# Decoder layer with decayed attention, context cross-attention and routed experts

A Trainium2 kernel in raw Bass, and a series of changes to it. Each change is traced through the code, then its result is given.

`passes` runs `body` for `i` from 0 to `B + 1`: the front half works on batch `i` (self-attention with decay), the back half on batch `i - 1` (context attention and routing), and the expert units on batch `i - 2`, except that pass `B` also runs the first `EARLY` units of the last batch. SP issues most of the DMA loads and all the stores, PE does the products and transposes into PSUM banks, ACT and DVE evacuate those banks, and Pool does side arithmetic such as the reciprocal square roots. Large products use F32R operands split into a high and a low part, and `split_product` accumulates three of the four cross terms. Dependences between engines go through named semaphores that the producing instruction, or a later one on its engine, increments and the consumer awaits with a constant threshold or one computed from counters such as `i`, the tile `t` and the unit `u`. `keep_clock` issues extra matmuls of `ident` with constants into a spare bank to keep PE busy.

## The inputs

The reference program's inputs, by name, type and shape:

~~~text
x: float32 [4, 256, 256]
ctx_512: float32 [4, 256, 64]
L0_attn_Wq: float32 [256, 256]
L0_attn_Wk: float32 [256, 256]
L0_attn_Wv: float32 [256, 256]
L0_attn_Wo: float32 [256, 256]
L0_attn_rms_w: float32 [256]
L0_xattn_W_k: float32 [64, 64]
L0_xattn_b_k: float32 [64]
L0_xattn_ln_gamma: float32 [256]
L0_xattn_ln_beta: float32 [256]
L0_ffn_Wr: float32 [256, 8]
L0_ffn_We: float32 [8, 256, 256]
L0_ffn_be: float32 [8, 256]
~~~

## The kernel

This version passes the check below. Parts that the changes do not touch are left out, as marked.

~~~python
from contextlib import ExitStack
import numpy as np
import concourse.bass as bass
from concourse import mybir
F32 = mybir.dt.float32
F32R = mybir.dt.float32r
U32 = mybir.dt.uint32
ALU = mybir.AluOpType
ACT = mybir.ActivationFunctionType
AX_X = mybir.AxisListType.X
P = 128
B, T, D = 4, 256, 256
TILES = T // P
KC = D // P
H, DH = 16, 16
GROUPS = H * DH // P
PAIRS = 4
QUADS = H // 4
ROT = DH // 4
DC = 64
E, TOP = 8, 2
UNITS = TILES * E // 2
EARLY = 6
LN_EPS, RMS_EPS, SIM_EPS = 1e-5, 1e-5, 1e-6
SIM_SCALE = T ** -0.5
FRONT_STEPS, BACK_STEPS = 2, 16
C_IDENT = 0
C_COS = C_IDENT + P
C_SIN = C_COS + TILES * ROT
C_KDEC = C_SIN + TILES * 2 * ROT
C_QDEC = C_KDEC + H
C_PICK = C_QDEC + GROUPS * P
C_BLOCK = C_PICK + 4
C_IOTA = C_BLOCK + P
C_ALL = C_IOTA + E
# ... lines 36 to 60 left out
    def __init__(self, each):
        self.each, self.n, self.i = each, 0, 0
    def begin(self, i):
        self.i, self.n = i, 0
    def tick(self):
        self.n += 1
        return 1
    def now(self):
        return self.i * self.each + self.n
def decoder_layer(nc, x, ctx, wq, wk, wv, wo, rms_w, w_k, b_k, ln_gamma, ln_beta, wr, we, be,
                  consts, decay, out):
    with ExitStack() as stack:
        def sb(name, shape, dt=F32):
            return stack.enter_context(nc.sbuf_tensor(name, shape, dt))
        def sem(name):
            return stack.enter_context(nc.semaphore(name))
# ... lines 77 to 97 left out
        xin = sb("xin", [P, TILES, D])
        xres = sb("xres", [P, TILES, D])
        cin = sb("cin", [P, TILES, DC])
        ctxT = sb("ctxT", [DC, T])
        kvT = sb("kvT", [TILES * DC, T])
        kv = sb("kv", [P, TILES, DC])
        stats = [sb(f"stats{n}", [P, TILES, 6]) for n in range(4)]
        mv = [sb(f"mv{n}", [P, TILES, 2]) for n in range(4)]
        ve = [sb(f"ve{n}", [P, TILES]) for n in range(4)]
        rs = [sb(f"rs{n}", [P, TILES]) for n in range(4)]
        norm = [sb(f"norm{n}", [P, TILES, D]) for n in range(3)]
        h1T = [sb(f"h1T_{n}", [P, KC, T], F32R) for n in ("hi", "lo")]
        qk = sb("qk", [P, TILES, 2 * D])
        rot_a = sb("rot_a", [P, TILES, 2 * H, 2, ROT])
        rot_b = sb("rot_b", [P, TILES, 2 * H, 2, ROT])
        vpad = sb("vpad", [P, TILES, H, 2 * DH])
        qx = sb("qx", [P, TILES, GROUPS, 4, P])
        kT = sb("kT", [P, TILES, GROUPS, P])
        kd = sb("kd", [P, D])
        qd = sb("qd", [P, GROUPS, P])
        state = sb("state", [P, GROUPS, P])
        probs = sb("probs", [P, TILES, H, P])
        attT = sb("attT", [P, TILES, GROUPS, P])
        sqT = sb("sqT", [P, TILES, GROUPS, P])
        rms_ve = sb("rms_ve", [P, TILES])
# ... lines 123 to 153 left out
        bank = [stack.enter_context(nc.psum_tensor(f"bank{n}", [P, 512], F32)) for n in range(6)]
        ebank = [stack.enter_context(nc.psum_tensor(f"ebank{n}", [P, 512], F32)) for n in range(2)]
        def is_last(b):
            return isinstance(b, int) and b == B - 1
        def biases_after(b):
            return 8 if isinstance(b, int) and b >= B - 2 else 12
        def expert_bank(b, u):
            if isinstance(b, int) and b == B - 2 and u >= EARLY:
                return bank[5 if u == 6 else 0]
            return bank[u] if 2 <= u < (EARLY if is_last(b) else 4) else ebank[(u + 1) % 2]
# ... lines 164 to 202 left out
        def passes(eng, body):
            body(0, True, False, False)
            body(1, True, True, False)
            with eng.Fori(2, B) as i:
                body(i, True, True, True)
            body(B, False, True, True)
            body(B + 1, False, False, True)
        @block.sync
        def _(sp):
            def load_x(i):
                sp.dma_start(xin[:], x[i].rearrange("(t p) d -> p t d", p=P)).then_inc(s_x, 16)
            load_x(0)
            for n, w in enumerate((wq, wk, wv)):
                sp.dma_start(w_qkv[:, :, n * D:(n + 1) * D], w.rearrange("(c p) n -> p c n", p=P)).then_inc(s_wqkv[n], 16)
            for t in range(TILES):
                sp.dma_start(b_ctx[t * DC:(t + 1) * DC], b_k.rearrange("(p a) -> p a", a=1)).then_inc(s_bx, 16)
# ... lines 219 to 231 left out
            def body(i, front, back, experts):
                if front and back:
                    sp.wait_ge(s_norm[0], TILES * i)
                    sp.wait_ge(s_xres, i)
                    load_x(i)
                    sp.wait_ge(s_c_ps, 3 * (i - 1) + 1)
                    sp.dma_start(cin[:], ctx[i].rearrange("(t p) d -> p t d", p=P)).then_inc(s_ctx, 16)
                if experts:
                    b = i - 2
                    for t, done in ((0, s_st0), (1, s_st1)):
                        sp.wait_ge(s_exd, TILES * E * (b + 1) - 1 + t)
                        sp.dma_start(out[b].rearrange("(t p) d -> p t d", p=P)[:, t, :], outb[:, t, :]).then_inc(done, 16)
# ... lines 244 to 247 left out
        def _(pool):
            nc.gpsimd.memset(nhalf[:], -0.5).then_inc(s_const, 1)
            nc.gpsimd.memset(onescol[:], 1.0).then_inc(s_const, 1)
            nc.gpsimd.memset(vpad[:], 0.0).then_inc(s_const, 1)
            nc.gpsimd.memset(b_e[:], 0.0).then_inc(s_const, 1)
            nc.gpsimd.memset(gate_s[:].bitcast(F32), 0.0).then_inc(s_const, 1)
            pool.wait_ge(s_const, 5)
            def rsqrt(dst, src, i, ready, done, each=1):
                pool.wait_ge(ready, each * (i + 1))
                nc.gpsimd.tensor_tensor(dst[:], src[:], nhalf[:], ALU.pow).then_inc(done, 1)
            def body(i, front, back, experts):
                if back:
                    rsqrt(rs[1], ve[1], i - 1, s_var[1], s_rstd[1])
# ... lines 261 to 268 left out
                for t in range(TILES if front else 0):
                    pool.wait_ge(s_qk, TILES * i + t + 1)
                    v = qk[:, t, :].rearrange("p (h a r) -> p h a r", a=2, r=DH // 2)
                    for a in range(2):
                        at = C_SIN + (t * 2 + a) * ROT
                        sin = cst[:, at:at + ROT].unsqueeze(1).to_broadcast([P, 2 * H, ROT])
                        nc.gpsimd.tensor_tensor(rot_b[:, t, :, a, :], v[:, :, 1 - a, 0:ROT], sin,
                                                ALU.mult).then_inc(s_rb, 1)
                if front:
                    pool.wait_ge(s_rot, TILES * i + 1)
                    kdec = cst[:, C_KDEC:C_KDEC + H].unsqueeze(2).to_broadcast([P, H, DH])
                    nc.gpsimd.tensor_tensor(kd[:].rearrange("p (h d) -> p h d", h=H),
                                            qk[:, 0, D:].rearrange("p (h d) -> p h d", h=H), kdec,
                                            ALU.mult).then_inc(s_kd, 1)
                if back:
                    rsqrt(rs[2], ve[2], i - 1, s_var[2], s_rstd[2])
# ... lines 285 to 288 left out
        def _(act):
# ... lines 290 to 296 left out
            def body(i, front, back, experts):
# ... lines 298 to 300 left out
                def high_weights(n):
                    act.wait_ge(s_wqkv[n], 16)
                    act.copy(w_qkv_s[0][:, :, n * D:(n + 1) * D], w_qkv[:, :, n * D:(n + 1) * D]).then_inc(s_wqkv_hi, 1)
                def high_experts(c):
                    act.wait_ge(s_we[c], 16)
                    act.copy(w_e_s[0][:, c], w_e[:, c]).then_inc(s_hi, 1)
                def transposed(n, b, banks, dst):
                    for t in range(TILES):
                        act.wait_ge(s_nT_ps[n], TILES * b + t + 1)
                        act.copy(dst[:, :, t * P:(t + 1) * P],
                                 banks[t][:, 0:D].rearrange("p (c n) -> p c n", c=KC)).then_inc(s_nT[n], 1)
                def queries_keys(t):
                    act.wait_ge(s_qkv_ps, TILES * i + t + 1)
                    act.copy(qk[:, t, :], bank[t][:]).then_inc(s_qk, 1)
                def values(t):
                    vp = vpad[:, t].rearrange("p (k a) n -> p k (a n)", a=2)
                    for a in range(2):
                        o = nc.scalar.copy(vp[:, :, a * 48:a * 48 + DH],
                                           bank[2 + t][:, 0:D].rearrange("p (k a n) -> p k a n", a=2, n=DH)[:, :, a, :])
                    o.then_inc(s_v, 1)
                def normalize_similarities(t):
                    act.activation(z[:, t], sim_banks[t][:, 0:T], ACT.Identity, bias=sim_b[:, t:t + 1],
                                   scale=rs[3][:, t:t + 1]).then_inc(s_z, 1)
                def softmax_exp(t):
                    act.wait_ge(s_nm, TILES * j + t + 1)
                    act.activation(ez[:, t], zb[:, t], ACT.Exp, bias=nmax[:, t:t + 1],
                                   accum_out=esum[:, t:t + 1]).then_inc(s_ez, 1)
                def head_queries(t):
                    act.wait_ge(s_qkT_ps, TILES * i + t + 1)
                    act.copy(kT[:, t], bank[t][:, D:].rearrange("p (g n) -> p g n", g=GROUPS))
                    for k in range(4):
                        o = act.activation(qx[:, t, :, k, :], bank[t][:, 0:D].rearrange("p (g n) -> p g n", g=GROUPS),
                                           ACT.Copy, scale=cst[:, C_PICK + k:C_PICK + k + 1])
                    o.then_inc(s_qkT, 1)
                def attention_out(t):
                    act.wait_ge(s_at_ps, TILES * i + t + 1)
                    src = bank[t][:, 0:D].rearrange("p (g n) -> p g n", g=GROUPS)
                    act.activation(sqT[:, t], src, ACT.Square)
                    act.copy(attT[:, t], src).then_inc(s_at, 1)
                if back:
                    transposed(1, j, bank[4:6], pT)
                if front and not back:
                    high_weights(0)
                if front:
                    transposed(0, i, bank[0:2], h1T[0])
                if front and not back:
                    high_weights(1)
                    high_weights(2)
                    act.wait_ge(s_wctxT_ps, 1)
                    for t in range(TILES):
                        act.copy(w_ctxT[:, t * DC:(t + 1) * DC], bank[4][0:DC, 0:DC]).then_inc(s_wctxT, 1)
                if back:
                    act.wait_ge(s_pk_ps, i)
                    act.activation(pkvT[:], pkv_bank[:, 0:P], ACT.Copy, scale=SIM_SCALE).then_inc(s_pk, 1)
                if front:
                    act.wait_ge(s_c_ps, 3 * i + 1)
                    act.copy(ctxT[:], bank[5][0:DC, 0:T]).then_inc(s_c, 1)
                    act.wait_ge(s_x, 16 * (i + 1))
                    if back:
# ... lines 360 to 365 left out
                if front:
# ... lines 367 to 369 left out
                    if not back:
                        act.wait_ge(s_bx, 32)
                    act.activation(kvT[:], bank[5][:, 0:T], ACT.Identity, bias=b_ctx[:]).then_inc(s_c, 1)
                if back:
                    softmax_exp(0)
# ... lines 375 to 379 left out
                if front:
                    values(1)
                    act.wait_ge(s_c_ps, 3 * i + 3)
                    act.copy(kv[:], bank[5][:, 0:TILES * DC].rearrange("p (t d) -> p t d", t=TILES)).then_inc(s_c, 1)
                    head_queries(1)
                if front and not back:
                    act.wait_ge(s_be, 48)
                    act.copy(b_e_s[:], b_e[:]).then_inc(s_be_hi, 1)
                    act.wait_ge(s_wr, 16)
                    act.copy(w_r_s[:, :, 0, :], w_r[:]).then_inc(s_hi, 1)
                    high_experts(0)
                if back:
# ... lines 392 to 410 left out
        def _(dve):
            vf, vb = Count(FRONT_STEPS), Count(BACK_STEPS)
            def ln_stats(n, src, ready):
                for t in range(TILES):
                    nc.vector.bn_stats(stats[n][:, t, :], src(t))
                dve.drain()
                for t in range(TILES):
                    nc.vector.bn_aggr(mv[n][:, t, :], stats[n][:, t, :])
                dve.drain()
                nc.vector.tensor_scalar(ve[n][:], mv[n][:, :, 1], SIM_EPS if n == 3 else LN_EPS, None,
                                        ALU.add).then_inc(ready, 1)
            def ln_apply(n, src, b):
                dve.wait_ge(s_rstd[n], b + 1)
                for t in range(TILES):
                    nc.vector.tensor_scalar(norm[n][:, t, :], src[:, t, :], mv[n][:, t, 0:1], rs[n][:, t:t + 1],
                                            ALU.subtract, ALU.mult).then_inc(s_norm[n], 1)
            def low_parts(n, b, banks, dst):
                for t in range(TILES):
                    dve.wait_ge(s_nT[n], TILES * b + t + 1)
                    cols = slice(t * P, (t + 1) * P)
                    nc.vector.tensor_tensor(dst[1][:, :, cols], banks[t][:, 0:D].rearrange("p (c n) -> p c n", c=KC),
                                            dst[0][:, :, cols].bitcast(F32), ALU.subtract).then_inc(s_nT_lo[n], 1)
            def add_units(b, q):
                for n in range(4 * q, 4 * q + 4):
# ... lines 435 to 442 left out
                    if last and not (isinstance(b, int) and b == 0):
                        dve.wait_ge(s_st0 if t == 0 else s_st1, 16 * b)
                    if e:
                        dve.wait_ge(s_exd, TILES * E * b + n - 1)
# ... lines 447 to 451 left out
            def body(i, front, back, experts):
# ... lines 453 to 457 left out
                def low_weights(n):
                    dve.wait_ge(s_wqkv_hi, n + 1)
                    nc.vector.tensor_tensor(w_qkv_s[1][:, :, n * D:(n + 1) * D], w_qkv[:, :, n * D:(n + 1) * D],
                                            w_qkv_s[0][:, :, n * D:(n + 1) * D].bitcast(F32),
                                            ALU.subtract).then_inc(s_wqkv_lo, 1)
                def low_experts(q):
                    if not (front and back) or experts:
                        return
                    cols = slice(2 * q * D, 2 * (q + 1) * D)
                    dve.wait_ge(s_hi, 1 + KC)
                    for c in range(KC):
                        nc.vector.tensor_tensor(w_e_s[1][:, c, cols], w_e[:, c, cols], w_e_s[0][:, c, cols].bitcast(F32),
                                                ALU.subtract).then_inc(s_lo, 1)
                def rotate(t):
                    dve.wait_ge(s_qk, TILES * i + t + 1)
                    rows = qk[:, t, :].rearrange("p (h r) -> p h r", r=DH // 2)[:, :, 0:ROT]
                    cos = cst[:, C_COS + t * ROT:C_COS + (t + 1) * ROT].unsqueeze(1).to_broadcast([P, 4 * H, ROT])
                    ra = rot_a[:, t].rearrange("p h a r -> p (h a) r")
                    rb = rot_b[:, t].rearrange("p h a r -> p (h a) r")
                    nc.vector.tensor_tensor(ra, rows, cos, ALU.mult).then_inc(v_front, vf.tick())
                    dve.wait_ge(v_front, vf.now())
                    dve.wait_ge(s_rb, 2 * (TILES * i + t + 1))
                    nc.vector.tensor_tensor(rows, ra, rb, ALU.add).then_inc(s_rot, 1)
                def softmax_input(t):
                    dve.wait_ge(s_z, TILES * j + t + 1)
                    nc.vector.tensor_tensor(zg[:, t], z[:, t], gam[:], ALU.mult)
                    dve.drain()
                    nc.vector.tensor_tensor_reduce(out=zb[:, t], in0=zg[:, t], in1=bet[:], scale=1.0,
                                                   scalar=-3.0e38, op0=ALU.add, op1=ALU.max,
                                                   accum_out=zmax[:, t:t + 1]).then_inc(v_back, vb.tick())
                    dve.wait_ge(v_back, vb.now())
                    nc.vector.tensor_scalar(nmax[:, t:t + 1], zmax[:, t:t + 1], -1.0, None,
                                            ALU.mult).then_inc(s_nm, 1)
                def residual2(t):
                    dve.wait_ge(s_ez, TILES * j + t + 1)
                    nc.vector.reciprocal(rsum[:, t:t + 1], esum[:, t:t + 1]).then_inc(v_back, vb.tick())
                    dve.wait_ge(v_back, vb.now())
                    nc.vector.scalar_tensor_tensor(out=x2[:, t, :], in0=ez[:, t], scalar=rsum[:, t:t + 1],
                                                   in1=x1[:, t, :], op0=ALU.mult, op1=ALU.add).then_inc(s_x2, 1)
                def decay_scores(t):
                    for n in range(QUADS):
                        dve.wait_ge(s_sc_ps, QUADS * (TILES * i + t) + n + 1)
                        nc.vector.tensor_tensor(probs[:, t, 4 * n:4 * n + 4, :],
                                                bank[2 + n][:].rearrange("p (h n) -> p h n", h=4),
                                                dec[:, 4 * n:4 * n + 4, :], ALU.mult).then_inc(s_sc, 1)
                def route():
                    dve.wait_ge(s_lg, i)
                    lgp = ln3_banks[0][:, 0:TILES * 2 * E].rearrange("p (t n e) -> p t e n", n=2, e=E)
                    nc.vector.tensor_reduce(lg[:], lgp, AX_X, ALU.add).then_inc(s_lg_read, 1)
                    dve.drain()
                    for t in range(TILES):
                        nc.vector.max(top[:, t, :], lg[:, t, :]).then_inc(v_back, vb.tick())
                    dve.wait_ge(v_back, vb.now())
                    nc.vector.tensor_tensor(gdiff[:], top[:, :, 1], top[:, :, 0], ALU.subtract).then_inc(s_gd, 1)
                    for t in range(TILES):
                        nc.vector.max_index(idx[:, t, :], top[:, t, :], lg[:, t, :]).then_inc(v_back, vb.tick())
                    dve.wait_ge(v_back, vb.now())
                    nc.vector.tensor_copy(idxf[:], idx[:, :, 0:TOP]).then_inc(v_back, vb.tick())
                    dve.wait_ge(v_back, vb.now())
                    iota = cst[:, C_IOTA:C_IOTA + E].unsqueeze(1).to_broadcast([P, TILES, E])
                    for k in range(TOP):
                        nc.vector.tensor_tensor(onehot[:, k], iota, idxf[:, :, k:k + 1].to_broadcast([P, TILES, E]),
                                                ALU.is_equal)
                    dve.wait_ge(s_ge, i)
                    nc.vector.tensor_scalar(gden[:], gexp[:], 1.0, None, ALU.add).then_inc(v_back, vb.tick())
                    dve.wait_ge(v_back, vb.now())
                    nc.vector.reciprocal(gw[:, 0, :], gden[:]).then_inc(v_back, vb.tick())
                    dve.wait_ge(v_back, vb.now())
                    nc.vector.tensor_tensor(gw[:, 1, :], gexp[:], gw[:, 0, :], ALU.mult).then_inc(v_back, vb.tick())
                    dve.wait_ge(v_back, vb.now())
                    for k in range(TOP):
                        nc.vector.tensor_tensor(gpart[:, k], onehot[:, k],
                                                gw[:, k, :].unsqueeze(2).to_broadcast([P, TILES, E]),
                                                ALU.mult).then_inc(v_back, vb.tick())
                    dve.wait_ge(v_back, vb.now())
                    nc.vector.tensor_tensor(gate[:], gpart[:, 0], gpart[:, 1], ALU.add).then_inc(s_gate, 1)
                    dve.wait_ge(s_gate, i)
                    nc.vector.tensor_copy(gate_s[:, :, 0:E], gate[:]).then_inc(v_back, vb.tick())
                    nc.vector.tensor_copy(gate_s[:, :, 64:64 + E], gate[:]).then_inc(v_back, vb.tick())
                    dve.wait_ge(v_back, vb.now())
                    nc.vector.tensor_tensor(gate_s[:, :, 32:32 + E], gate[:], gate_s[:, :, 0:E].bitcast(F32),
                                            ALU.subtract).then_inc(s_gate_s, 1)
                def late(steady=None, last=None):
                    q = steady if front else last
                    if experts and q is not None:
                        add_units(i - 2, q)
# ... lines 544 to 546 left out
                    return
                if back:
                    dve.wait_ge(s_x1, TILES * i)
                    ln_stats(1, lambda t: x1[:, t, :], s_var[1])
                if front:
                    dve.wait_ge(s_x, 16 * (i + 1))
                    ln_stats(0, lambda t: xin[:, t, :], s_var[0])
                if back:
                    ln_apply(1, x1, j)
                late(steady=0, last=0)
                if front:
                    ln_apply(0, xin, i)
                low_experts(0)
                late(steady=1)
                late(steady=2)
                if front and not back:
                    low_weights(0)
                if front:
                    low_parts(0, i, bank[0:2], h1T)
                if front and not back:
                    low_weights(1)
                    low_weights(2)
                    dve.wait_ge(s_cst, 16)
                late(last=1)
                if back:
                    dve.wait_ge(s_sim, i)
                    ln_stats(3, lambda t: sim_banks[t][:, 0:T], s_sv)
                    low_experts(1)
                    dve.wait_ge(s_sr, i)
                    nc.vector.scalar_tensor_tensor(out=sim_b[:], in0=mv[3][:, :, 0], scalar=-1.0, in1=rs[3][:],
                                                   op0=ALU.mult, op1=ALU.mult).then_inc(s_sb, 1)
                late(last=2)
                if back:
                    softmax_input(0)
                if front:
                    rotate(0)
                if back:
                    softmax_input(1)
                    residual2(0)
                if front:
# ... lines 587 to 596 left out
                if front:
                    if not back:
                        dve.wait_ge(s_wo, 16 * (1 + KC))
                        for c in range(KC):
                            nc.vector.tensor_scalar(w_o[:, c, :], w_o[:, c, :], rms_col[:, c:c + 1], None,
                                                    ALU.mult).then_inc(s_wo_scaled, 1)
                        dve.wait_ge(s_dec, 16)
                    decay_scores(0)
                    dve.wait_ge(s_qkT, TILES * i + 2)
                    if back:
                        dve.wait_ge(s_at_ps, TILES * i)
                    nc.vector.tensor_tensor(qd[:], bank[1][:, 0:D].rearrange("p (g n) -> p g n", g=GROUPS),
                                            cst[:, C_QDEC:C_QDEC + D].rearrange("p (g n) -> p g n", g=GROUPS),
                                            ALU.mult).then_inc(s_qd, 1)
                if back:
                    low_parts(2, j, ln3_banks, h3T)
                if front:
                    dve.wait_ge(s_st_ps, i + 1)
                    nc.vector.tensor_tensor(state[:], bank[0][:, 0:D].rearrange("p (g n) -> p g n", g=GROUPS),
                                            cst[:, C_BLOCK:C_BLOCK + P].unsqueeze(1).to_broadcast([P, GROUPS, P]),
                                            ALU.mult).then_inc(s_st, 1)
                if front:
                    decay_scores(1)
                if back:
                    route()
                if front and not back:
                    dve.wait_ge(s_be_hi, 1)
                    nc.vector.tensor_tensor(b_e_s[64:96], b_e[64:96], b_e_s[64:96].bitcast(F32), ALU.subtract).then_inc(s_be_lo, 1)
                    dve.wait_ge(s_hi, 1)
                    nc.vector.tensor_tensor(w_r_s[:, :, 1, :], w_r[:], w_r_s[:, :, 0, :].bitcast(F32), ALU.subtract).then_inc(s_lo, 1)
                    dve.wait_ge(s_gb, 32)
                if front:
                    for t in range(TILES):
                        dve.wait_ge(s_ss, TILES * i + t + 1)
                        nc.vector.tensor_scalar(rms_ve[:, t:t + 1], bank[4 + t][:, 0:1], 1.0 / D, RMS_EPS,
                                                ALU.mult, ALU.add).then_inc(s_rms_var, 1)
                    low_experts(3)
                    dve.wait_ge(s_rms_rstd, i + 1)
                    dve.wait_ge(s_xres, i + 1)
                    for t in range(TILES):
                        dve.wait_ge(s_y, TILES * i + t + 1)
                        nc.vector.scalar_tensor_tensor(out=x1[:, t, :], in0=bank[2 + t][:, 0:D],
                                                       scalar=rms_rs[:, t:t + 1], in1=xres[:, t, :],
                                                       op0=ALU.mult, op1=ALU.add).then_inc(s_x1, 1)
                assert (not front or vf.n == vf.each) and (not back or vb.n == vb.each), (vf.n, vb.n)
            passes(dve, body)
        @block.tensor
        def _(pe):
            pe.wait_ge(s_cst, 16)
            def split_product(dst, a, b, a_cols, b_cols):
                parts = [(0, 0), (1, 0), (0, 1)]
                for n, (ka, kb) in enumerate(parts):
                    for c in range(KC):
                        mm = pe.matmul(dst, a[ka][:, c, a_cols], b[kb][:, c, b_cols],
                                       start=(n == 0 and c == 0), stop=(n == 2 and c == KC - 1))
                return mm
            def keep_clock(n, dst, cols=512):
                for _ in range(n):
                    pe.matmul(dst[:, 0:cols], ident, cst[:, 0:cols], start=True, stop=True)
            def transposes(n, b, banks):
                for t in range(TILES):
                    pe.wait_ge(s_norm[n], TILES * b + t + 1)
                    for c in range(KC):
                        mm = pe.transpose(banks[t][:, c * P:(c + 1) * P], norm[n][:, t, c * P:(c + 1) * P], ident)
                    mm.then_inc(s_nT_ps[n], 1)
            def body(i, front, back, experts):
                j = i - 1
# ... lines 664 to 666 left out
                def expert_unit(b, u):
                    q, t = divmod(u, TILES)
                    if is_last(b):
                        if u < 2:
                            pe.wait_ge(s_exd, TILES * E * (b - 1) + 8 + 3 + t)
                        elif u == 2:
                            pe.wait_ge(s_lg_read, b + 1)
                        elif u >= EARLY:
                            pe.wait_ge(s_exd, TILES * E * b + 3 + t)
                    elif u == 1:
                        pe.wait_ge(s_lg_read, b + 1)
                    elif u in (2, 3):
                        pe.wait_ge(s_x1, TILES * (b + 1) + t + 1)
                    elif isinstance(b, int) and b == B - 2 and u >= EARLY:
                        pass
                    elif u >= 4:
                        pe.wait_ge(s_exd, TILES * E * b + (0 if u < 6 else 8) + 3 + t)
                    split_product(expert_bank(b, u)[:], h3T, w_e_s, slice(t * P, (t + 1) * P),
                                  slice(2 * q * D, 2 * (q + 1) * D)).then_inc(s_ex, 1)
                def qkv(t):
                    pe.wait_ge(s_nT_lo[0], TILES * i + t + 1)
                    cols = slice(t * P, (t + 1) * P)
                    split_product(bank[t][:], h1T, w_qkv_s, cols, slice(0, 2 * D))
                    if first and t == 0:
                        pe.wait_ge(s_wqkv_lo, 3)
                    if t == 0:
                        pe.wait_ge(s_c, 3 * i + 1)
                    elif back:
                        pe.wait_ge(s_z, TILES * i)
                    split_product(bank[2 + t][:, 0:D], h1T, w_qkv_s, cols, slice(2 * D, 3 * D)).then_inc(s_qkv_ps, 1)
                def scores(t):
                    pe.wait_ge(s_v, TILES * (i + 1))
                    pe.wait_ge(s_qkT, TILES * i + t + 1)
                    for g in range(GROUPS):
                        for half in range(2):
                            n = 2 * g + half
                            if t > 0:
                                pe.wait_ge(s_sc, QUADS * (TILES * i + t - 1) + n + 1)
                            rows = slice(64 * half, 64 * half + 64)
                            pe.matmul(bank[2 + n][:], kT[rows, t, g, :], qx[rows, t, g, :, :],
                                      start=True, stop=True).then_inc(s_sc_ps, 1)
                def state_product():
                    pe.wait_ge(s_kd, i + 1)
                    for g in range(GROUPS):
                        vg = vpad[:, 0].rearrange("p (k a) n -> p k (a n)", a=2)[:, g * PAIRS:(g + 1) * PAIRS]
                        vg = vg.rearrange("p k (u n) -> p k u n", n=DH)[:, :, 0:4:3, :]
                        mm = pe.matmul(bank[0][:, g * P:(g + 1) * P], kd[:, g * P:(g + 1) * P], vg,
                                       start=True, stop=True)
                    mm.then_inc(s_st_ps, 1)
                def attend(t):
                    if t == 0:
                        pe.wait_ge(s_st, i + 1)
                    else:
                        pe.wait_ge(s_qd, i + 1)
                    for g in range(GROUPS):
                        for par in range(2):
                            for q in range(PAIRS):
                                h = g * 8 + q * 2 + par
                                if h % 4 == 0:
                                    pe.wait_ge(s_sc, QUADS * (TILES * i + t) + h // 4 + 1)
                                mm = pe.matmul(bank[t][32 * q:32 * q + 32, g * P:(g + 1) * P], vpad[:, t, h, :],
                                               probs[:, t, h, :],
                                               start=(par == 0), stop=(par == 1 and t == 0))
                        if t == 1:
                            for q in range(PAIRS):
                                mm = pe.matmul(bank[t][32 * q:32 * q + 32, g * P:(g + 1) * P],
                                               state[:, g, 32 * q:32 * q + 32], qd[:, g, :], start=False, stop=True)
                    mm.then_inc(s_at_ps, 1)
                def project(t):
                    pe.wait_ge(s_at, TILES * i + t + 1)
                    for g in range(GROUPS):
                        mm = pe.matmul(bank[4 + t][:, 0:1], sqT[:, t, g, :], onescol[:],
                                       start=(g == 0), stop=(g == GROUPS - 1))
                    mm.then_inc(s_ss, 1)
                    for g in range(GROUPS):
                        mm = pe.matmul(bank[2 + t][:, 0:D], attT[:, t, g, :], w_o[:, g, :],
                                       start=(g == 0), stop=(g == GROUPS - 1))
                    mm.then_inc(s_y, 1)
                def late(steady=(), last=()):
                    for u in (steady if front else last) if experts else ():
                        if back or u >= EARLY:
                            expert_unit(i - 2, u)
                if front and back and not experts:
                    keep_clock(3, ebank[0])
                if experts:
                    pe.wait_ge(s_lo, 1 + KC * E // 2)
                late(steady=(0, 1, 2, 3, 4), last=(0, 1))
                if back:
                    transposes(1, j, bank[4:6])
                late(steady=(5,), last=(2,))
                if front:
                    if experts:
                        pe.wait_ge(s_gb_sb, i - 1)
                    pe.wait_ge(s_ctx, 16 * (i + 1))
                    transposes(0, i, bank[0:2])
                if back:
                    if experts and front:
                        pe.wait_ge(s_exd, TILES * E * (i - 2) + 7)
                    pe.wait_ge(s_c, 3 * i)
                    pe.wait_ge(s_nT[1], TILES * i)
                    for c in range(TILES):
                        for t in range(TILES):
                            mm = pe.matmul(pkv_bank[t * DC:(t + 1) * DC, 0:P], kv[:, c, :], pT[:, c, t * P:(t + 1) * P],
                                           start=(c == 0), stop=(c == TILES - 1))
                    mm.then_inc(s_pk_ps, 1)
                late(last=(3,))
                if front:
                    for t in range(TILES):
                        mm = pe.transpose(bank[5][0:DC, t * P:(t + 1) * P], cin[:, t, :], ident)
                    mm.then_inc(s_c_ps, 1)
                if first:
                    pe.wait_ge(s_wx, 16)
                    pe.transpose(bank[4][0:DC, 0:DC], w_ctx[:], ident[0:DC, 0:DC]).then_inc(s_wctxT_ps, 1)
                if back:
                    if experts and front:
                        pe.wait_ge(s_exd, TILES * E * (i - 2) + 8)
                    pe.wait_ge(s_pk, i)
                    for t in range(TILES):
                        half = slice(t * DC, (t + 1) * DC)
                        mm = pe.matmul(sim_banks[t][:, 0:T], pkvT[half, :], kvT[half, :], start=True, stop=True)
                    mm.then_inc(s_sim, 1)
                if first:
                    keep_clock(1, ebank[0])
                late(steady=(6,), last=(4, 5, 6, 7))
                if back and not front:
                    pe.wait_ge(s_exd, TILES * E * (i - 2) + 8)
                    keep_clock(6, bank[2])
                if front:
                    if first:
                        pe.wait_ge(s_wqkv_lo, 2)
                    qkv(0)
                    if first:
                        pe.wait_ge(s_wctxT, TILES)
                    pe.matmul(bank[5][:, 0:T], w_ctxT[:], ctxT[:], start=True, stop=True).then_inc(s_c_ps, 1)
                    qkv(1)
                    for t in range(TILES):
                        if t == 0:
                            pe.wait_ge(s_c, 3 * i + 2)
                        pe.wait_ge(s_rot, TILES * i + t + 1)
                        for b in range(2 * GROUPS):
                            mm = pe.transpose(bank[t][:, b * P:(b + 1) * P], qk[:, t, b * P:(b + 1) * P], ident)
                        mm.then_inc(s_qkT_ps, 1)
                        if t == 0:
                            for c in range(TILES):
                                mm = pe.transpose(bank[5][:, c * DC:(c + 1) * DC], kvT[0:DC, c * P:(c + 1) * P], ident[0:DC, 0:DC])
                            mm.then_inc(s_c_ps, 1)
                            late(steady=(7,))
                            if not experts:
                                keep_clock(2, ebank[0])
                    pe.wait_ge(s_c, 3 * i + 3)
                    scores(0)
                if back:
                    if front and experts:
                        pe.wait_ge(s_exd, TILES * E * j)
                    transposes(2, j, ln3_banks)
                    if not front:
                        pe.wait_ge(s_z, TILES * i)
                        keep_clock(1, bank[1])
                if first:
                    keep_clock(1, ebank[0])
                if front:
                    state_product()
                    scores(1)
                if back:
                    pe.wait_ge(s_lo, 1)
                    for t in range(TILES):
                        pe.wait_ge(s_nT_lo[2], TILES * j + t + 1)
                        for n in range(2):
                            for c in range(KC):
                                w = w_r_s[:, c] if n == 0 else w_r_s[:, c, 0]
                                dst = ln3_banks[0][:, t * 2 * E:(t * 2 + 2 - n) * E]
                                mm = pe.matmul(dst, h3T[n][:, c, t * P:(t + 1) * P], w,
                                               start=(n == 0 and c == 0), stop=(n == 1 and c == KC - 1))
                    mm.then_inc(s_lg, 1)
                if front:
                    attend(0)
                    if first:
                        keep_clock(1, ebank[0], 256)
                    attend(1)
                    pe.wait_ge(s_wo_scaled, KC)
                    project(0)
                elif back:
                    for u in range(3):
                        expert_unit(j, u)
                if back:
                    pe.wait_ge(s_be_lo, 1)
                    if not front:
                        pe.wait_ge(s_exd, TILES * E * j)
                    pe.wait_ge(s_gate_s, i)
                    for t in range(TILES):
                        mm = pe.transpose(bank[0][:, t * P:(t + 1) * P], gate_s[:, t, :].bitcast(F32), ident)
                    mm.then_inc(s_gT_ps, 1)
                if front:
                    project(1)
                elif back:
                    expert_unit(j, 3)
                if back:
                    pe.wait_ge(s_gT, i)
                    for t in range(TILES):
                        mm = pe.matmul(bank[1][:, t * D:(t + 1) * D], gateT[:, t * P:(t + 1) * P], b_e_s[:],
                                       start=True, stop=True)
                    mm.then_inc(s_gb_ps, 1)
                if back and not front:
                    for u in range(4, EARLY):
                        expert_unit(j, u)
            passes(pe, body)
_INS = ["x", "ctx_512", "L0_attn_Wq", "L0_attn_Wk", "L0_attn_Wv", "L0_attn_Wo", "L0_attn_rms_w",
        "L0_xattn_W_k", "L0_xattn_b_k", "L0_xattn_ln_gamma", "L0_xattn_ln_beta",
        "L0_ffn_Wr", "L0_ffn_We", "L0_ffn_be"]
def kernel(**inputs):
# ... lines 877 to 882 left out
    for name, value in named:
        a = np.ascontiguousarray(value)
        arrays[f"in_{name}"] = a
        args.append(nc.dram_tensor(f"in_{name}", a.shape, mybir.dt.from_np(a.dtype), kind="ExternalInput").ap())
    args.append(nc.dram_tensor("out_0", (B, T, D), F32, kind="ExternalOutput").ap())
# ... lines 888 to 891 left out
~~~

## The check

Each version is built for the chip and then run in the instruction-level simulator with its race detector on. The run must end, and the outputs must be finite and agree with the reference within bounds. A version can fail by a data race (a PSUM bank conflict among them), a semaphore race, a deadlock, NaN or inf, wrong values, a read of memory that it has not written, or a refusal by the build. The simulator fills memory that was never written with NaN and refuses most reads of bytes that still belong to an earlier tile.

## Change 1, to the kernel above

~~~diff
--- before.py
+++ after.py
@@ -748,8 +748,6 @@
                             expert_unit(i - 2, u)
                 if front and back and not experts:
                     keep_clock(3, ebank[0])
-                if experts:
-                    pe.wait_ge(s_lo, 1 + KC * E // 2)
                 late(steady=(0, 1, 2, 3, 4), last=(0, 1))
                 if back:
                     transposes(1, j, bank[4:6])
@@ -822,8 +820,6 @@
                     if not front:
                         pe.wait_ge(s_z, TILES * i)
                         keep_clock(1, bank[1])
-                if first:
-                    keep_clock(1, ebank[0])
                 if front:
                     state_product()
                     scores(1)
~~~

The change deletes PE's wait for `s_lo` to reach `1 + KC * E // 2` before the expert units, and drops one `keep_clock` on `ebank[0]` in the first pass. Two things are to be checked: whether units 0 and 1 read `w_e_s[1]` only after the `low_experts` writes of those columns are ordered before PE, and whether every later use of `ebank[0]` is independent of the dropped matmul.

In the pass with `i` = 1, DVE runs `low_experts(0)` and `low_experts(1)`, which fill columns 0 to 511 and 512 to 1023 of `w_e_s[1]`, and later `route()`. That function executes `dve.drain()` before its last instruction brings `s_gate_s` to 1. The Trainium skill (PSUM — Partial Sum Buffer) states that a drain waits for the engine to go fully idle, so those writes have landed. PE passes `pe.wait_ge(s_gate_s, i)` in that same pass, ahead of all its work in pass 2. Units 0 and 1 have `q` = 0 and read columns 0 to 511, so they are ordered.

Units 2 and 3 wait for `s_x1` to reach 3 and 4. Pass 0 supplies 2, and the next increments stand behind `low_experts(3)` in DVE's FIFO queue. Units 4 to 7 follow on PE.

The dropped `keep_clock` carries no increment. Pass 1 rewrites `ebank[0]` with `keep_clock(3, ebank[0])`, and unit 1 opens its 512 columns with `start` set, so nothing accumulates onto the old contents.

Verdict: it passes the check.

Result: the version passed the check.

## Change 2, to the kernel above

~~~diff
--- before.py
+++ after.py
@@ -107,6 +107,7 @@
         rs = [sb(f"rs{n}", [P, TILES]) for n in range(4)]
         norm = [sb(f"norm{n}", [P, TILES, D]) for n in range(3)]
         h1T = [sb(f"h1T_{n}", [P, KC, T], F32R) for n in ("hi", "lo")]
+        h1T_full = sb("h1T_full", [P, KC, T])
         qk = sb("qk", [P, TILES, 2 * D])
         rot_a = sb("rot_a", [P, TILES, 2 * H, 2, ROT])
         rot_b = sb("rot_b", [P, TILES, 2 * H, 2, ROT])
@@ -342,7 +343,7 @@
                 if front and not back:
                     high_weights(0)
                 if front:
-                    transposed(0, i, bank[0:2], h1T[0])
+                    transposed(0, i, bank[0:2], h1T[0] if back else h1T_full)
                 if front and not back:
                     high_weights(1)
                     high_weights(2)
@@ -561,7 +562,7 @@
                 late(steady=2)
                 if front and not back:
                     low_weights(0)
-                if front:
+                if front and back:
                     low_parts(0, i, bank[0:2], h1T)
                 if front and not back:
                     low_weights(1)
@@ -683,12 +684,28 @@
                         pe.wait_ge(s_exd, TILES * E * b + (0 if u < 6 else 8) + 3 + t)
                     split_product(expert_bank(b, u)[:], h3T, w_e_s, slice(t * P, (t + 1) * P),
                                   slice(2 * q * D, 2 * (q + 1) * D)).then_inc(s_ex, 1)
+                def full_product(dst, cols, w_cols):
+                    for c in range(KC):
+                        mm = pe.matmul(dst, h1T_full[:, c, cols], w_qkv[:, c, w_cols], start=(c == 0), stop=(c == KC - 1))
+                    return mm
+                def qkv_first(t):
+                    pe.wait_ge(s_nT[0], TILES * (i + 1) if t == 0 else TILES * i + t + 1)
+                    cols = slice(t * P, (t + 1) * P)
+                    if t == 0:
+                        pe.wait_ge(s_wqkv[0], 16)
+                        pe.wait_ge(s_wqkv[1], 16)
+                    full_product(bank[t][:], cols, slice(0, 2 * D))
+                    if t == 0:
+                        pe.wait_ge(s_wqkv[2], 16)
+                    full_product(bank[2 + t][:, 0:D], cols, slice(2 * D, 3 * D)).then_inc(s_qkv_ps, 1)
                 def qkv(t):
-                    pe.wait_ge(s_nT_lo[0], TILES * i + t + 1)
+                    if first:
+                        return qkv_first(t)
+                    if t == 0:
+                        pe.wait_ge(s_wqkv_lo, 3)
+                    pe.wait_ge(s_nT_lo[0], TILES * (i - 1) + t + 1)
                     cols = slice(t * P, (t + 1) * P)
                     split_product(bank[t][:], h1T, w_qkv_s, cols, slice(0, 2 * D))
-                    if first and t == 0:
-                        pe.wait_ge(s_wqkv_lo, 3)
                     if t == 0:
                         pe.wait_ge(s_c, 3 * i + 1)
                     elif back:
@@ -746,6 +763,9 @@
                     for u in (steady if front else last) if experts else ():
                         if back or u >= EARLY:
                             expert_unit(i - 2, u)
+                if first:
+                    keep_clock(1, ebank[0])
+                    keep_clock(1, ebank[0], 256)
                 if front and back and not experts:
                     keep_clock(3, ebank[0])
                 if experts:
@@ -785,15 +805,11 @@
                         half = slice(t * DC, (t + 1) * DC)
                         mm = pe.matmul(sim_banks[t][:, 0:T], pkvT[half, :], kvT[half, :], start=True, stop=True)
                     mm.then_inc(s_sim, 1)
-                if first:
-                    keep_clock(1, ebank[0])
                 late(steady=(6,), last=(4, 5, 6, 7))
                 if back and not front:
                     pe.wait_ge(s_exd, TILES * E * (i - 2) + 8)
                     keep_clock(6, bank[2])
                 if front:
-                    if first:
-                        pe.wait_ge(s_wqkv_lo, 2)
                     qkv(0)
                     if first:
                         pe.wait_ge(s_wctxT, TILES)
~~~

The change computes the first pass's query, key and value products from `h1T_full` and `w_qkv` in `qkv_first`, leaving `split_product` to later passes. Two things are to be checked: whether the first pass's matmul into `bank[5]` is ordered after ACT's copy of `bank[5]` into `ctxT`, and whether the shifted `s_nT_lo[0]` thresholds match the increments `low_parts` makes in each later pass.

In pass 0, ACT issues two `w_ctxT` copies, which bring `s_wctxT` to 2. Only then does it execute `act.wait_ge(s_c_ps, 3 * i + 1)` and `act.copy(ctxT[:], bank[5][0:DC, 0:T]).then_inc(s_c, 1)`. PE used to await `s_c` at 1 inside `qkv(0)`, but `return qkv_first(t)` now leaves before that line. `qkv_first` awaits `s_nT[0]` at 2, counting ACT copies earlier still, and the three `s_wqkv` DMA counts. The last wait before `pe.matmul(bank[5][:, 0:T], w_ctxT[:], ctxT[:], start=True, stop=True)` is `s_wctxT` at `TILES`, and both increments it counts precede the `ctxT` copy. PE can therefore read `ctxT` while ACT has yet to write it.

The same matmul also overwrites `bank[5]`, which that ACT copy reads; this second fault comes behind the first because a matmul reads its operands before it writes.

`low_parts` now runs under `if front and back`, so pass 1 brings `s_nT_lo[0]` to 1 and 2, exactly `TILES * (i - 1) + t + 1`. That place holds; the read of `ctxT` is the race.

Verdict: it fails with a data race.

Result: the version failed with a data race.

~~~text
RaceCondition: Single-core race (core 0)
READ(ctxT) without proper synchronization with prior op WRITE(ctxT) which is Activation instruction #12, but this READ is only synchronized with Activation instructions through #11.
Prior Instruction I-251 : ACT TensorCopy wait:S[context_step_in_psum]>=1 out=[dt.float32@ctxT_set:[[256, 64], [1, 256]]] in=[dt.float32@bank5_set:[[512, 64], [1, 256]]]  update:S[context_step_on_sbuf]++1
Current Instruction I-1226 :  PE Matmult wait:S[wctxT_ready]>=2 out=[dt.float32@bank5_set:[[512, 128], [1, 256]]] in=[dt.float32@ctxT_set:[[256, 64], [1, 256]], dt.float32@w_ctxT_set:[[128, 64], [1, 128]]] start_tensor_calc=True stop_tensor_calc=True tile_size=(64, 128) tile_position=(0, 0)  update:S[context_step_in_psum]++1
~~~

## Change 3, to the kernel above

~~~diff
--- before.py
+++ after.py
@@ -828,7 +828,7 @@
                     state_product()
                     scores(1)
                 if back:
-                    pe.wait_ge(s_lo, 1)
+                    pe.wait_ge(s_lo, 1 + KC)
                     for t in range(TILES):
                         pe.wait_ge(s_nT_lo[2], TILES * j + t + 1)
                         for n in range(2):
@@ -840,8 +840,6 @@
                     mm.then_inc(s_lg, 1)
                 if front:
                     attend(0)
-                    if first:
-                        keep_clock(1, ebank[0], 256)
                     attend(1)
                     pe.wait_ge(s_wo_scaled, KC)
                     project(0)
~~~

The change raises PE's `s_lo` threshold before the routing matmuls from 1 to `1 + KC`, and removes a 256-column `keep_clock` on `ebank[0]` between `attend(0)` and `attend(1)`. Two things are to be checked: whether DVE can bring `s_lo` to `1 + KC` without needing anything PE issues after that wait, and whether no later use of `ebank[0]` relies on the removed matmul.

`s_lo` receives 1 in pass 0 from the `w_r_s[:, :, 1, :]` subtraction and `KC` = 2 in pass 1 from `low_experts(0)`, so the new threshold of 3 is met once that call has finished. On DVE `low_experts(0)` stands ahead of `low_parts(0, i, bank[0:2], h1T)`. PE's `qkv(0)` in pass 1 waits for `s_nT_lo[0]` to reach `TILES * i + t + 1` = 3, and only that `low_parts` call supplies the third increment, since pass 0 gave 2. The Trainium skill (TensorE: Matmul & The Clock Gate) calls DVE a strict FIFO, so the `low_experts(0)` instructions have already gone ahead when PE gets past `qkv(0)`. The routing matmuls come later on PE, and DVE needs nothing beyond them to reach 3. Later passes find `s_lo` above 3 already.

The removed `keep_clock` wrote 256 columns of `ebank[0]` and incremented no semaphore. `attend(0)` and `attend(1)` write `bank[0]` and `bank[1]`. The next writer of `ebank[0]` is `keep_clock(3, ebank[0])` in pass 1, with `start=True` over 512 columns, and unit 1 later opens the same bank with `start` set.

Verdict: it passes the check.

Result: the version passed the check.

## Change 4, to the kernel above

~~~diff
--- before.py
+++ after.py
@@ -107,6 +107,7 @@
         rs = [sb(f"rs{n}", [P, TILES]) for n in range(4)]
         norm = [sb(f"norm{n}", [P, TILES, D]) for n in range(3)]
         h1T = [sb(f"h1T_{n}", [P, KC, T], F32R) for n in ("hi", "lo")]
+        h1T_full = sb("h1T_full", [P, KC, T])
         qk = sb("qk", [P, TILES, 2 * D])
         rot_a = sb("rot_a", [P, TILES, 2 * H, 2, ROT])
         rot_b = sb("rot_b", [P, TILES, 2 * H, 2, ROT])
@@ -342,7 +343,7 @@
                 if front and not back:
                     high_weights(0)
                 if front:
-                    transposed(0, i, bank[0:2], h1T[0])
+                    transposed(0, i, bank[0:2], h1T[0] if back else h1T_full)
                 if front and not back:
                     high_weights(1)
                     high_weights(2)
@@ -561,7 +562,7 @@
                 late(steady=2)
                 if front and not back:
                     low_weights(0)
-                if front:
+                if front and back:
                     low_parts(0, i, bank[0:2], h1T)
                 if front and not back:
                     low_weights(1)
@@ -683,12 +684,28 @@
                         pe.wait_ge(s_exd, TILES * E * b + (0 if u < 6 else 8) + 3 + t)
                     split_product(expert_bank(b, u)[:], h3T, w_e_s, slice(t * P, (t + 1) * P),
                                   slice(2 * q * D, 2 * (q + 1) * D)).then_inc(s_ex, 1)
+                def full_product(dst, cols, w_cols):
+                    for c in range(KC):
+                        mm = pe.matmul(dst, h1T_full[:, c, cols], w_qkv[:, c, w_cols], start=(c == 0), stop=(c == KC - 1))
+                    return mm
+                def qkv_first(t):
+                    pe.wait_ge(s_nT[0], TILES * (i + 1) if t == 0 else TILES * i + t + 1)
+                    cols = slice(t * P, (t + 1) * P)
+                    if t == 0:
+                        pe.wait_ge(s_wqkv[0], 16)
+                        pe.wait_ge(s_wqkv[1], 16)
+                    full_product(bank[t][:], cols, slice(0, 2 * D))
+                    if t == 0:
+                        pe.wait_ge(s_wqkv[2], 16)
+                    full_product(bank[2 + t][:, 0:D], cols, slice(2 * D, 3 * D)).then_inc(s_qkv_ps, 1)
                 def qkv(t):
-                    pe.wait_ge(s_nT_lo[0], TILES * i + t + 1)
+                    if first:
+                        return qkv_first(t)
+                    if t == 0:
+                        pe.wait_ge(s_wqkv_lo, 3)
+                    pe.wait_ge(s_nT_lo[0], TILES * (i - 1) + t + 1)
                     cols = slice(t * P, (t + 1) * P)
                     split_product(bank[t][:], h1T, w_qkv_s, cols, slice(0, 2 * D))
-                    if first and t == 0:
-                        pe.wait_ge(s_wqkv_lo, 3)
                     if t == 0:
                         pe.wait_ge(s_c, 3 * i + 1)
                     elif back:
@@ -746,6 +763,9 @@
                     for u in (steady if front else last) if experts else ():
                         if back or u >= EARLY:
                             expert_unit(i - 2, u)
+                if first:
+                    keep_clock(1, ebank[0])
+                    keep_clock(1, ebank[0], 256)
                 if front and back and not experts:
                     keep_clock(3, ebank[0])
                 if experts:
@@ -785,17 +805,14 @@
                         half = slice(t * DC, (t + 1) * DC)
                         mm = pe.matmul(sim_banks[t][:, 0:T], pkvT[half, :], kvT[half, :], start=True, stop=True)
                     mm.then_inc(s_sim, 1)
-                if first:
-                    keep_clock(1, ebank[0])
                 late(steady=(6,), last=(4, 5, 6, 7))
                 if back and not front:
                     pe.wait_ge(s_exd, TILES * E * (i - 2) + 8)
                     keep_clock(6, bank[2])
                 if front:
-                    if first:
-                        pe.wait_ge(s_wqkv_lo, 2)
                     qkv(0)
                     if first:
+                        pe.wait_ge(s_c, 1)
                         pe.wait_ge(s_wctxT, TILES)
                     pe.matmul(bank[5][:, 0:T], w_ctxT[:], ctxT[:], start=True, stop=True).then_inc(s_c_ps, 1)
                     qkv(1)
~~~

The change computes the first pass's query, key and value products from `h1T_full` and `w_qkv` in `qkv_first`, and changes several first-pass waits and `keep_clock` calls. Two things are to be checked: whether the `s_c` wait orders the first matmul into `bank[5]` after ACT's copy into `ctxT`, and whether the shifted `s_nT_lo[0]` thresholds match the increments `low_parts` makes in each later pass.

ACT increments `s_c` three times per front pass: for `ctxT`, for `kvT` and for `kv`. The first increment of all belongs to `act.copy(ctxT[:], bank[5][0:DC, 0:T])` in pass 0. PE now executes `pe.wait_ge(s_c, 1)`, with only the `s_wctxT` wait between it and `pe.matmul(bank[5][:, 0:T], w_ctxT[:], ctxT[:], start=True, stop=True)`. That one wait orders both the read of `ctxT` and the overwrite of `bank[5]` after the copy. The copy awaits `s_c_ps` at 1, and PE issued the transposes into `bank[5]` that supply it before `qkv(0)`, so the wait closes no circle.

The `low_parts` call for `h1T` runs only under `if front and back`, adding 2 to `s_nT_lo[0]` in each front pass from 1 on. Pass 1 awaits 1 and 2, pass 2 awaits 3 and 4, which is `TILES * (i - 1) + t + 1`. In pass 0 `qkv_first` awaits `s_nT[0]` at 2, so both ACT copies into `h1T_full` are finished and `bank[0]` and `bank[1]` are free. The waits on `s_wqkv` at 16 cover the raw weights, and `s_wqkv_lo` at 3 covers the split ones later.

Verdict: it passes the check.

Result: the version passed the check.

## Change 5, on top of change 4

~~~diff
--- before.py
+++ after.py
@@ -689,7 +689,7 @@
                         mm = pe.matmul(dst, h1T_full[:, c, cols], w_qkv[:, c, w_cols], start=(c == 0), stop=(c == KC - 1))
                     return mm
                 def qkv_first(t):
-                    pe.wait_ge(s_nT[0], TILES * (i + 1) if t == 0 else TILES * i + t + 1)
+                    pe.wait_ge(s_nT[0], t + 1)
                     cols = slice(t * P, (t + 1) * P)
                     if t == 0:
                         pe.wait_ge(s_wqkv[0], 16)
~~~

The change makes `qkv_first` wait for `s_nT[0]` to reach `t + 1`, so its product for tile 0 waits for one transposed tile instead of both. Two things are to be checked: whether `full_product` for tile 0 reads only the columns of `h1T_full` that ACT's first copy wrote, and whether each overwrite of `bank[t]` follows ACT's read of that bank.

For each tile ACT's `transposed` copies `banks[t][:, 0:D]` into `dst[:, :, t * P:(t + 1) * P]` and increments `s_nT[0]`. In pass 0 the destination is `h1T_full`, so a count of 1 means that columns 0 to 127 are written for both values of `c`. `full_product` for tile 0 reads `h1T_full[:, c, cols]` with `cols` running from 0 to 127 and `c` from 0 to 1. Those are exactly the columns of the first copy. Tile 1 reads columns 128 to 255 and waits for a count of 2, as it did before.

`qkv_first(0)` writes `bank[0]` and `bank[2]`. ACT's only read of `bank[0]` here is the copy that gave count 1. The second copy may still be reading `bank[1]`, a different tensor of 512 fp32 values per partition, which the Trainium skill (PSUM — Partial Sum Buffer) gives as one whole bank. `qkv_first(1)` overwrites `bank[1]` only after count 2, when that copy is complete. PE's transposes of the normalized `x` into these banks precede the products in its own order.

Verdict: it passes the check.

Result: the version passed the check.

## Change 6, on top of change 5

~~~diff
--- before.py
+++ after.py
@@ -839,13 +839,11 @@
                     if not front:
                         pe.wait_ge(s_z, TILES * i)
                         keep_clock(1, bank[1])
-                if first:
-                    keep_clock(1, ebank[0])
                 if front:
                     state_product()
                     scores(1)
                 if back:
-                    pe.wait_ge(s_lo, 1)
+                    pe.wait_ge(s_lo, 1 + KC)
                     for t in range(TILES):
                         pe.wait_ge(s_nT_lo[2], TILES * j + t + 1)
                         for n in range(2):
@@ -857,8 +855,6 @@
                     mm.then_inc(s_lg, 1)
                 if front:
                     attend(0)
-                    if first:
-                        keep_clock(1, ebank[0], 256)
                     attend(1)
                     pe.wait_ge(s_wo_scaled, KC)
                     project(0)
~~~

The change removes two first-pass `keep_clock` calls on `ebank[0]` and raises PE's `s_lo` threshold before the routing matmuls from 1 to `1 + KC`. Two things are to be checked: whether DVE can bring `s_lo` to `1 + KC` without needing anything PE issues after that wait, and whether no later use of `ebank[0]` relies on the removed matmuls.

`s_lo` gains 1 in pass 0 from the `w_r_s[:, :, 1, :]` subtraction and `KC` = 2 from `low_experts(0)` in pass 1, which makes the awaited 3. In the version it starts from, `low_parts(0, i, bank[0:2], h1T)` first runs in pass 1, behind `low_experts(0)` on DVE. PE's `qkv(0)` in pass 1 waits for `s_nT_lo[0]` to reach `TILES * (i - 1) + t + 1` = 1, an increment that only this `low_parts` call supplies. DVE's queue is strict FIFO by the Trainium skill (TensorE: Matmul & The Clock Gate), so the `low_experts(0)` work went ahead of it. PE reaches the routing matmuls after `qkv(0)`, hence the raised wait depends on nothing that PE has still to issue.

Neither removed `keep_clock` increments a semaphore. `state_product`, `scores(1)` and the two `attend` calls write `bank[0]` to `bank[5]`, never `ebank[0]`. Pass 1 begins with `keep_clock(3, ebank[0])`, and unit 1 in pass 2 opens all 512 columns of that bank with `start` set, so both replace the contents.

Verdict: it passes the check.

Result: the version passed the check.

## Change 7, on top of change 5

~~~diff
--- before.py
+++ after.py
@@ -557,12 +557,11 @@
                 late(steady=0, last=0)
                 if front:
                     ln_apply(0, xin, i)
-                low_experts(0)
                 late(steady=1)
                 late(steady=2)
                 if front and not back:
                     low_weights(0)
-                if front and back:
+                if front:
                     low_parts(0, i, bank[0:2], h1T)
                 if front and not back:
                     low_weights(1)
@@ -572,7 +571,6 @@
                 if back:
                     dve.wait_ge(s_sim, i)
                     ln_stats(3, lambda t: sim_banks[t][:, 0:T], s_sv)
-                    low_experts(1)
                     dve.wait_ge(s_sr, i)
                     nc.vector.scalar_tensor_tensor(out=sim_b[:], in0=mv[3][:, :, 0], scalar=-1.0, in1=rs[3][:],
                                                    op0=ALU.mult, op1=ALU.mult).then_inc(s_sb, 1)
~~~

The change removes the `low_experts(0)` and `low_experts(1)` calls and makes DVE run `low_parts` for `h1T` in the first pass too. Two things are to be checked: whether the remaining DVE work fills `w_e_s[1]` and brings `s_lo` to `1 + KC * E // 2`, and whether first-pass `low_parts` reads a written `h1T[0]` and reads `bank[0:2]` before `qkv_first` overwrites them.

`w_e_s[1]` has four column slices, `q` from 0 to 3, each of `2 * D` = 512 columns. PE's threshold `1 + KC * E // 2` is 9: one increment for `w_r_s` and `KC` = 2 for each slice. With slices 0 and 1 dropped, `s_lo` stops at 1 + 2 * 2 = 5, so PE would stick at that wait in pass 2. This fault lies two passes in.

Pass 0 comes first. There `back` is False, and `transposed(0, i, bank[0:2], h1T[0] if back else h1T_full)` sends both of ACT's copies to `h1T_full`. Those copies raise `s_nT[0]` to 1 and 2, which satisfies the wait in `low_parts`. DVE then subtracts `dst[0][:, :, cols].bitcast(F32)`, where `dst[0]` is `h1T[0]`, a buffer ACT first fills in pass 1.

`qkv_first` awaits `s_nT[0]` and the `s_wqkv` DMA counts but not `s_nT_lo[0]`, so PE's overwrite of `bank[t]` is also unordered against DVE's read there. Whichever way that falls, the first `low_parts` instruction of pass 0 already reads `h1T[0]` unwritten.

Verdict: it reads memory that it has not written, or goes out of bounds.

Result: the version read memory that it had not written, or went out of bounds.

~~~text
RuntimeError: Attempt to read data for sbuf tensor h1T_hi (id: 53) accessed memory that's uninitialized
~~~
